# A change to a kernel

A Trainium2 kernel in raw Bass for eight cores. Each change is traced through the code before it is run; then its result is given, and at the end why.

## The inputs

From the reference program:

~~~python
kernel_name = 'mk_audio_tower_d1_tok_audfeat1024_r4_edd173'
~~~

The reference program's inputs, by name, type and shape, before any split over the cores:

~~~text
x: float32 [128, 250, 256]
L0_tok_w: float32 [256, 256]
L0_attn_time_maa_x: float32 [256]
L0_attn_time_maa_wkvrg: float32 [5, 256]
L0_attn_tm_w1: float32 [256, 160]
L0_attn_tm_w2: float32 [5, 32, 256]
L0_attn_time_decay: float32 [256]
L0_attn_td_w1: float32 [256, 64]
L0_attn_td_w2: float32 [64, 256]
L0_attn_time_faaaa: float32 [16, 16]
L0_attn_Wr: float32 [256, 256]
L0_attn_Wk: float32 [256, 256]
L0_attn_Wv: float32 [256, 256]
L0_attn_Wg: float32 [256, 256]
L0_attn_Wo: float32 [256, 256]
L0_attn_ln_w: float32 [256]
L0_attn_ln_b: float32 [256]
L0_ffn_combine_weights: float32 [2048, 8]
L0_ffn_top_idx: int32 [512, 8]
L0_ffn_W1: float32 [8, 256, 1024]
L0_ffn_b1: float32 [8, 1024]
L0_ffn_W2: float32 [8, 1024, 256]
L0_ffn_b2: float32 [8, 256]
~~~

## The kernel

This version passes the check below. Parts that the changes do not touch are left out, as marked.

~~~python
from contextlib import ExitStack
import concourse.bass as bass
from concourse import mybir
F32 = mybir.dt.float32
I32 = mybir.dt.int32
BF16 = mybir.dt.bfloat16
ALU = mybir.AluOpType
ACT = mybir.ActivationFunctionType
AX_X = mybir.AxisListType.X
P = 128
C = 256
NC = C // P
T = 125
B = 128
NCORES = 8
BL = B // NCORES
EPS = 1e-5
SIZES = (4, 4, 4, 4)
NG = len(SIZES)
assert sum(SIZES) == BL
STARTS = tuple(sum(SIZES[:g]) * T for g in range(NG))
GB = max(SIZES)
GT = GB * T
K = 16
HEADS = P // K
LORA = 32
NMIX = 5
DW = 64
UNITS = NC * K
BATCH = 4
BATCHES = UNITS // BATCH
QUAD = 32
VREP_RING, RING, RS_RING = 4, 4, 10
PADS, MADE = 3, 6
E, CAP, FF, NTOK = 8, 512, 1024, 2048
NF = FF // P
TPE = CAP // P
NQ = E * NF
HID_RING, H_BANKS = 4, 2
EARLY = 5
MOE = "moe"
MSEQ = -(-NTOK // T)
MFULL = MSEQ // NCORES
MT = MFULL * T + NTOK - (MSEQ - 1) * T
MTILES = -(-MT // P)
PLACES = 104
PASSES = -(-MT // PLACES)
assert PLACES <= P
assert MSEQ == NCORES * MFULL + 1 and MT <= STARTS[NG - 2]
COL = {"maa_x": 0, "maa": NC, "decay": NC * 6, "u": NC * 7, "ln_w": NC * 8, "ln_b": NC * 9}
NPAR = NC * 10
AHEAD_SLOT = {"tok0": 17, "tok1": 18, "mean": 21, "var": 25}
AHEAD_STEP = {"diff": 10, "gate": 20, "cent": 23, "xn": 28, "sx": 28, "xxx": 30}
SOONER = {1: 8}
FRONT_SLOT = {"m": 0, "m4": 1, "td": 6, "ww0": 8, "ww1": 8, "k0": 10, "k1": 11, "v0": 13, "v1": 14, "r0": 15, "r1": 16,
              "g0": 22, "g1": 23,
              **{f"delta{f}{c}": (3, 5, 7, 9, 12)[f] for f in range(NMIX) for c in range(NC)}}
RUK_SLOT = {"ruk0": 24, "ruk1": 26}
SCAN_SLOT = {"var0": 27}
TAIL_SLOT = {"var1": 9, "out0": 18, "out1": 20}
TAKE_0, TAKE_1 = 23, 7
YLAG = 5
FRONT_BANKS, TAIL_BANKS = 5, 1
NORM_WALK, FIRST_STEP_WALK, STEP_LAG = NG, NG + 1, -2
NORM_SLOT = {"mean": 2, "var": 7, "turn0": 14, "turn1": 15, "turn2": 16}
GATHER_AT, TAKE_STEP, SCATTER_AT, LISTS_STEP = 1, 2, 4, 1
MATCH_STEP = 5
LAYER_LAG = 2
STEPS, STEP_SLOTS = 1, 1
def walks():
    def at(g):
        return g if 0 <= g < NG else None
    return [(at(s + 1), at(s), at(s - 1), at(s - 2)) for s in range(-1, NG + 3)]
def steps_of(n, u):
    at = (n - FIRST_STEP_WALK) * UNITS + u - STEP_LAG
    return [q for q in range(at * STEPS // STEP_SLOTS, (at + 1) * STEPS // STEP_SLOTS) if 0 <= q < NQ]
def ahead_at(step, g):
    return (AHEAD_SLOT | AHEAD_STEP)[step] - SOONER.get(g, 0)
def pe_uses(kind):
    uses = []
# ... lines 81 to 88 left out
    if kind == "tail":
        for n in range(len(walks())):
            for u in range(UNITS):
                for q in steps_of(n, u):
                    e, step = divmod(q, NF)
# ... lines 94 to 101 left out
FRONT_TURN = {(use, g): n for n, (_, _, use, g) in enumerate(pe_uses("front"))}
TAIL_TURN = {(use, g): n for n, (_, _, use, g) in enumerate(pe_uses("tail"))}
def value_of(u):
    return u % BATCH * (K // BATCH) + u % K // BATCH
def lora_rows(f):
    first = f * LORA if f < NMIX - 1 else (f - 1) * LORA
    return slice(first, first + LORA)
def wait(eng, sem, value):
    if value > 0:
        eng.wait_ge(sem, value)
def tower(nc, d):
    with ExitStack() as ctx:
        def sb(name, shape, dt=F32):
            return ctx.enter_context(nc.sbuf_tensor(name, shape, dt))
        def ps(name):
            return ctx.enter_context(nc.psum_tensor(name, [P, 512], F32))
        def sem(name):
            return ctx.enter_context(nc.semaphore(name))
# ... lines 120 to 132 left out
        ahead_buf = sb("ahead_buf", [P, 6 * NC * GT])
        def ahead_part(first, chunks):
            return ahead_buf[:, first * GT:(first + chunks) * GT].rearrange("p (c n) -> p c n", n=GT)
        x_in = ahead_part(0, 2 * NC)
# ... lines 137 to 142 left out
        xn = sb("xn", [P, NC, GB, T + 1])
        sx = sb("sx", [P, NC, GT])
        m_buf = sb("m_buf", [P, 3 * GT])
# ... lines 146 to 148 left out
        w_s = sb("w_s", [P, 2, NC, GB, T])
        k_s = sb("k_s", [P, 2, NC, GT])
        r_s = sb("r_s", [P, 2, NC, GB, T])
        v_f = sb("v_f", [P, 2, NC, GT])
        gate = sb("gate", [P, 2, NC, GT])
        y_now = sb("y_now", [P, 2, NC, GT])
        vrep = sb("vrep", [P, VREP_RING, GT])
# ... lines 156 to 161 left out
        slots = sb("slots", [P, P])
        slot_col = sb("slot_col", [P, 1])
        b1 = sb("b1", [P, E, NF])
        b2 = sb("b2", [E, C])
        h_moe = sb("h_moe", [P, NC, MT])
        idx = sb("idx", [P, E * TPE], I32)
        idx_f = sb("idx_f", [P, E * TPE])
        row_of = sb("row_of", [P, E, E], BF16)
        pos8 = sb("pos8", [E, MT])
        scale8 = sb("scale8", [E, MT])
        pos_t = sb("pos_t", [P, MTILES, E])
        most8 = sb("most8", [E, 1])
        most = sb("most", [1, 1])
        overflow = sb("overflow", [1, 1], I32)
        x_rows = sb("x_rows", [P, MTILES, C])
        flat_f = x_f[:].rearrange("p f c n -> p (f c n)")
        same = flat_f[:, 0:E * TPE * MT // 2].bitcast(BF16).rearrange("p (t n) -> p t n", n=MT)
        flat_gate = gate[:].rearrange("p a c n -> p (a c n)")
        ids = flat_gate[:, 0:MT]
        own_w, present, places, ones8 = (flat_gate[0:E, (n + 1) * MT:(n + 2) * MT] for n in range(4))
        w2 = ahead_buf[:, 0:2 * NF * C].rearrange("p (s n c) -> p s n c", s=2, n=NF)
        moe_cent, moe_sq, moe_xn = (ahead_buf[:, 2 * NF * C + n * NC * MT:2 * NF * C + (n + 1) * NC * MT]
                                    .rearrange("p (c n) -> p c n", n=MT) for n in range(3))
        scale_wide, pos_wide = (t.rearrange("p s n -> p (s n)").rearrange("p (s n) -> p s n", s=2)
                                for t in (moe_cent, moe_sq))
        w1 = flat_f[:, 0:2 * NC * FF].rearrange("p (s c f) -> p s c f", s=2, c=NC)
        hid = flat_f[:, 2 * NC * FF:2 * NC * FF + HID_RING * PLACES].rearrange("p (s n) -> p s n", s=HID_RING)
        x_got = m_buf[:, 0:2 * NC * PLACES].rearrange("p (s n) -> p s n", s=2)
        o_rows = m_buf[:, 2 * C:4 * C].rearrange("p (s n) -> p s n", s=2)
        pick = sx[:].rearrange("p c n -> p (c n)")[:, 0:2 * MTILES * PLACES] \
            .rearrange("p (s j n) -> p s j n", s=2, j=MTILES)
        spread = xn[:].rearrange("p c b t -> p (c b t)")[:, 0:2 * MT].rearrange("p (s n) -> p s n", s=2)
        front_bank = [ps(f"front{n}") for n in range(FRONT_BANKS)]
        tail_bank = [ps(f"tail{n}") for n in range(TAIL_BANKS)]
        y_ps = ps("y_ps")
        kv = ps("kv")
        h_banks, o_bank, sum_banks = front_bank[0:H_BANKS], front_bank[2], front_bank[3:5]
        params_ready = sem("params_ready")
        lists_ready = sem("lists_ready")
        biases_ready = sem("biases_ready")
        picks_made = sem("picks_made")
        same_ready = sem("same_ready")
        counted = sem("counted")
        count_step = sem("count_step")
        pos_ready = sem("pos_ready")
        turned = sem("turned")
        turned_read = sem("turned_read")
        flag_ready = sem("flag_ready")
        moe_squared = sem("moe_squared")
# ... lines 211 to 215 left out
        h_filled = sem("h_filled")
        hid_ready = sem("hid_ready")
        hid_used = sem("hid_used")
        o_ready = sem("o_ready")
        lists_wide = [sem(f"lists_wide{n}") for n in range(2)]
        spread_made = sem("spread_made")
        outputs_padded = sem("outputs_padded")
        scattered = sem("scattered")
        places_moved = sem("places_moved")
        moe_summed = sem("moe_summed")
# ... lines 226 to 232 left out
        w_v_ready = sem("w_v_ready")
        front_filled = [sem(f"front_filled{n}") for n in range(FRONT_BANKS)]
        front_read = [sem(f"front_read{n}") for n in range(FRONT_BANKS)]
        tail_filled = [sem(f"tail_filled{n}") for n in range(TAIL_BANKS)]
        tail_read = [sem(f"tail_read{n}") for n in range(TAIL_BANKS)]
        x_loaded = sem("x_loaded")
        diff_ready = sem("diff_ready")
        gated = sem("gated")
        h_ready = sem("h_ready")
        res_ready = sem("res_ready")
        squared = sem("squared")
        rstd_ready = sem("rstd_ready")
        xn_ready = sem("xn_ready")
        sx_ready = sem("sx_ready")
        xxx_ready = sem("xxx_ready")
        xf_ready = sem("xf_ready")
        xw_ready = sem("xw_ready")
        decay_ready = sem("decay_ready")
        r_copied = sem("r_copied")
        vrep_loaded = [sem(f"vrep_loaded{n}") for n in range(VREP_RING)]
        kv_ready = sem("kv_ready")
        v_stored = [[sem(f"v_stored{n}{c}") for c in range(NC)] for n in range(2)]
        scanned = sem("scanned")
        rs_ready = sem("rs_ready")
        y_part = sem("y_part")
        y_read = sem("y_read")
        y_squared = sem("y_squared")
        yrstd_ready = sem("yrstd_ready")
        yn_ready = sem("yn_ready")
        affine_ready = sem("affine_ready")
        z_ready = sem("z_ready")
        stored = sem("stored")
        x_dram = d["x"].rearrange("a (c p) n -> p (a c) n", p=P)
        out_dram = d["out"].rearrange("(c p) n -> p c n", p=P)
        def place(use, g):
            if (use, g) in FRONT_TURN:
                turn, n = divmod(FRONT_TURN[use, g], FRONT_BANKS)
                return front_bank[n], turn, front_filled[n], front_read[n]
            turn, n = divmod(TAIL_TURN[use, g], TAIL_BANKS)
            return tail_bank[n], turn, tail_filled[n], tail_read[n]
        def bank_of(use, g):
            return place(use, g)[0]
        def read_sem(use, g):
            return place(use, g)[3]
        def free(eng, use, g):
            _, turn, _, read = place(use, g)
            wait(eng, read, turn)
        def filled(eng, use, g):
            _, turn, fill, _ = place(use, g)
            wait(eng, fill, turn + 1)
        def was_read(eng, use, g):
            _, turn, _, read = place(use, g)
            wait(eng, read, turn + 1)
        def cols(g):
            return MT if g == MOE else SIZES[g] * T
        def by_seq(ap):
            return ap.rearrange("p (b t) -> p b t", t=T)
        def moe_cols(g):
            return min(max(MT - STARTS[g], 0), cols(g))
        def stores(count):
            return sum(moe_cols(g) < cols(g) for g in range(max(count, 0)))
        w1_dram = d["W1"].rearrange("e (c p) f -> e p c f", p=P)
        w2_dram = d["W2"].rearrange("e (n p) c -> e p n c", p=P)
        def rows_of(j):
            return min(P, MT - j * P)
        def load_w1(eng, e):
            eng.dma_start(w1[:, e % 2], w1_dram[e % E]).then_inc(w_loaded[e % 2], 16)
        def load_w2(eng, e):
            eng.dma_start(w2[:, e % 2], w2_dram[e % E]).then_inc(w_loaded[e % 2], 16)
        def load_lists(eng, e):
            for wide, source in ((scale_wide, scale8), (pos_wide, pos8)):
                eng.dma_start(wide[:, e % 2, :],
                              source[e % E:e % E + 1, :].unsqueeze(1).to_broadcast([1, P, MT])) \
                    .then_inc(lists_wide[e % 2], 16)
        def if_overflow(engine):
            engine.wait_ge(flag_ready, 1)
            return engine.If(engine.value_load(overflow[0:1, 0:1], min_val=0, max_val=1) > 0)
        block = ctx.enter_context(nc.Block())
        def each_slot(eng_slot):
            for n, stages in enumerate(walks()):
                for u in range(UNITS):
                    eng_slot(n, u, *stages)
        def load_x(eng, g):
            eng.dma_start(x_in[:, :, 0:cols(g)], x_dram[:, :, STARTS[g]:STARTS[g] + cols(g)]).then_inc(x_loaded, 16)
        def load_square(eng, tile, name, done):
            eng.dma_start(tile[:], d[name].rearrange("(c p) n -> p c n", p=P)).then_inc(done, 16)
        SMALL = 1 + NMIX + 2 + 4
        def make_diff(engine, g):
            engine.tensor_tensor(diff[:, :, 0:cols(g)], x_in[:, 0:NC, 0:cols(g)], x_in[:, NC:2 * NC, 0:cols(g)],
                                 ALU.subtract).then_inc(diff_ready, 1)
        def make_sx(engine, g):
            for c in range(NC):
                last = engine.tensor_tensor(by_seq(sx[:, c, 0:cols(g)]), xn[:, c, 0:SIZES[g], 0:T],
                                            xn[:, c, 0:SIZES[g], 1:T + 1], ALU.subtract)
            last.then_inc(sx_ready, 1)
        @block.sync
        def _(sp):
# ... lines 330 to 342 left out
            sp.dma_start(slots[:], d["slots"]).then_inc(biases_ready, 16)
            sp.dma_start(slot_col[:], d["slot_col"]).then_inc(biases_ready, 16)
            sp.dma_start(b1[:], d["b1"].rearrange("p (e n) -> p e n", e=E)).then_inc(biases_ready, 16)
            sp.dma_start(b2[:], d["b2"]).then_inc(biases_ready, 16)
            def spread_values(u, g):
                c, v = u // K, value_of(u)
                if u % K == 0:
                    sp.wait_ge(v_stored[g % 2][c], 16 * (g // 2 + 1))
                wait(sp, kv_ready, g * UNITS + u - VREP_RING + 1)
                rows = d["v_rows"][g % 2, c, v * HEADS:(v + 1) * HEADS, 0:cols(g)]
                sp.dma_start(vrep[:, u % VREP_RING, 0:cols(g)], rows.unsqueeze(0).to_broadcast([K, HEADS, cols(g)])) \
                    .then_inc(vrep_loaded[u % VREP_RING], 16)
            def slot(n, u, ahead, front, scan, tail):
                if scan is not None:
                    spread_values(u, scan)
                if n == NORM_WALK and u == 8:
                    sp.wait_ge(xn_ready, NG)
                    sp.wait_ge(res_ready, NG)
                    filled(sp, "m4", NG - 1)
                    for e in range(2):
# ... lines 363 to 379 left out
            sp.wait_ge(moe_summed, NC)
            sp.dma_start(out_dram[:, :, 0:MT], h_moe[:]).then_inc(moe_stored, 16)
            sp.wait_ge(moe_stored, 16)
        @block.tensor
        def _(pe):
            pe.wait_ge(made, MADE)
            pe.wait_ge(tok_ready, 16)
            def dense(use, g, weights, moving):
                bank, _, fill, _ = place(use, g)
                free(pe, use, g)
                for i in range(NC):
                    last = nc.tensor.matmul(bank[:, 0:cols(g)], weights(i), moving(i)[:, 0:cols(g)],
                                            start=(i == 0), stop=(i == NC - 1))
                last.then_inc(fill, 1)
            def single(use, g, weights, moving):
                bank, _, fill, _ = place(use, g)
                free(pe, use, g)
                nc.tensor.matmul(bank[:, 0:cols(g)], weights, moving[:, 0:cols(g)], start=True, stop=True) \
                    .then_inc(fill, 1)
            def choose_rows():
                pe.wait_ge(picks_made, E + 1)
                for t in range(E * TPE):
                    if t % TPE == 0:
                        pe.wait_ge(same_ready, t // TPE + 1)
                    last = nc.tensor.matmul(y_ps[0:E, 0:MT], row_of[:, t // TPE, :], same[:, t, :],
                                            start=(t == 0), stop=(t == E * TPE - 1))
                last.then_inc(counted, 1)
            def turn_places():
                pe.wait_ge(pos_ready, 1)
                for j in range(MTILES):
                    rows = slice(j * P, j * P + rows_of(j))
                    nc.tensor.transpose(y_ps[0:rows_of(j), j * E:(j + 1) * E], pos8[:, rows], ident[0:E, 0:E])
                at = MTILES * E
                nc.tensor.transpose(y_ps[0:1, at:at + E], most8[:], ident[0:E, 0:E]).then_inc(turned, 1)
            def norm_use(use, g):
                bank, _, fill, _ = place(use, g)
# ... lines 416 to 421 left out
                elif use == "var":
                    pe.wait_ge(moe_squared, 1)
                    dense(use, g, lambda i: mean_w[:], lambda i: moe_sq[:, i, :])
                else:
                    j = int(use[-1])
                    pe.wait_ge(moe_xn_ready, 1)
                    free(pe, use, g)
                    for i in range(NC):
                        last = nc.tensor.transpose(bank[0:rows_of(j), i * P:(i + 1) * P],
                                                   moe_xn[:, i, j * P:j * P + rows_of(j)], ident[:])
                    last.then_inc(fill, 1)
            def gather(e):
                pe.wait_ge(pick_ready, e + 1)
                if e == 0:
                    for j in range(MTILES):
                        was_read(pe, f"turn{j}", MOE)
                bank, _, fill, _ = place(f"gather{e}", MOE)
                free(pe, f"gather{e}", MOE)
                for i in range(NC):
                    for j in range(MTILES):
                        last = nc.tensor.matmul(bank[:, i * PLACES:(i + 1) * PLACES], x_rows[:, j, i * P:(i + 1) * P],
                                                pick[:, e % 2, j, :], start=(j == 0), stop=(j == MTILES - 1))
                last.then_inc(fill, 1)
            def first_layer(q):
                e, n = divmod(q, NF)
                if n == 0:
                    pe.wait_ge(w_loaded[e % 2], 32 * (e // 2 + 1))
                    was_read(pe, f"gather{e}", MOE)
                wait(pe, hid_ready, q - H_BANKS + 1)
                for i in range(NC):
                    last = nc.tensor.matmul(h_banks[q % H_BANKS][:, 0:PLACES], w1[:, e % 2, i, n * P:(n + 1) * P],
                                            x_got[:, e % 2, i * PLACES:(i + 1) * PLACES],
                                            start=(i == 0), stop=(i == NC - 1))
                last.then_inc(h_filled, 1)
            def second_layer(q):
                e, n = divmod(q, NF)
                pe.wait_ge(hid_ready, q + 1)
                if n == 0:
                    wait(pe, o_ready, e)
                nc.tensor.matmul(o_bank[0:PLACES, 0:C], hid[:, q % HID_RING, :], w2[:, e % 2, n, :],
                                 start=(n == 0), stop=(n == NF - 1)).then_inc(hid_used, 1)
            def scatter(e):
                if e == 0:
                    pe.wait_ge(biases_ready, 16 * 4)
                    for c in range(NC):
                        nc.tensor.matmul(sum_banks[c][:, 0:MT], b2[:, c * P:(c + 1) * P], scale8[:], start=True,
                                         stop=False, skip_group_check=True)
                pe.wait_ge(o_ready, e + 1)
                pe.wait_ge(spread_made, e + 1)
                for c in range(NC):
                    last = nc.tensor.matmul(sum_banks[c][:, 0:MT], o_rows[:, e % 2, c * P:(c + 1) * P],
                                            spread[:, e % 2, :], start=False, stop=True, skip_group_check=True)
                last.then_inc(scattered, 1)
            def expert_step(q):
                e, n = divmod(q, NF)
                if q == 0:
                    gather(0)
                first_layer(q)
                if n == GATHER_AT and e + 1 < E:
                    gather(e + 1)
                if q >= LAYER_LAG:
                    second_layer(q - LAYER_LAG)
                if n == SCATTER_AT and e > 0:
                    scatter(e - 1)
                if q == NQ - 1:
                    for late in range(NQ - LAYER_LAG, NQ):
                        second_layer(late)
                    scatter(e)
            def front_use(use, g):
                chunk = int(use[-1]) if use[-1].isdigit() else 0
                out = slice(chunk * P, (chunk + 1) * P)
                if use in ("tok0", "tok1"):
                    wait(pe, diff_ready, g + 1)
                    dense(use, g, lambda i: w_tok[:, i, out], lambda i: diff[:, i, :])
                elif use == "mean":
                    wait(pe, h_ready, g + 1)
                    dense(use, g, lambda i: mean_w[:], lambda i: h2[:, i, :])
# ... lines 499 to 501 left out
                elif use in ("m", "m4"):
                    if g == 0 and use == "m":
                        pe.wait_ge(small_ready, 16 * SMALL)
                    wait(pe, xxx_ready, (g + 1) * NC)
                    first = 0 if use == "m" else LORA
                    dense(use, g, lambda i: tm_w1[:, i, first:first + P], lambda i: sq_xxx[:, i, :])
                elif use.startswith("delta"):
                    f = int(use[-2])
                    was_read(pe, "m" if f < NMIX - 1 else "m4", g)
                    single(use, g, tm_w2[:, f, out], m_a if f < NMIX - 1 else m_b)
                elif use == "td":
                    wait(pe, xw_ready, g + 1)
# ... lines 514 to 525 left out
            def tail_use(use, g):
                c = int(use[-1])
                if use in ("ruk0", "ruk1"):
                    was_read(pe, f"r{c}", g)
                    single(use, g, head_u[:, c, :], rk[:, c, :])
                elif use in ("var0", "var1"):
                    wait(pe, y_squared, g * NC + c + 1)
                    single(use, g, head_mean[:], y_sq[:, c, :])
                else:
                    wait(pe, z_ready, g * NC + NC)
                    dense(use, g, lambda i: w_o[:, i, c * P:(c + 1) * P], lambda i: y[:, g % 2, i, :])
            def sum_keys(b, g):
                c, j = divmod(b, K // BATCH)
                wait(pe, rs_ready, g * UNITS + (b + 1) * BATCH)
                if j == 0:
                    wait(pe, y_read, g * NC + c)
                for q in range(BATCH):
                    u = b * BATCH + q
                    last = nc.tensor.matmul(y_ps[q * QUAD:(q + 1) * QUAD, 0:cols(g)], value_sum[:, j, :],
                                            rs[:, (g * UNITS + u) % RS_RING, 0:cols(g)], start=(j == 0),
                                            stop=(j == K // BATCH - 1))
                last.then_inc(y_part, 1)
# ... lines 548 to 579 left out
        def _(dve):
# ... lines 581 to 588 left out
            nc.vector.memset(state[:, :, 0:1], 0.0).then_inc(made, 1)
            nc.vector.memset(xn[:, :, :, 0:1], 0.0).then_inc(made, 1)
            def set_up():
                dve.wait_ge(small_ready, 16 * SMALL)
# ... lines 593 to 604 left out
                last.then_inc(w_v_ready, 1)
            def compare_lists(first, last_expert):
                if first == 0:
                    dve.wait_ge(lists_ready, 16 * 4)
                    nc.vector.tensor_copy(idx_f[:], idx[:]).then_inc(count_step, 1)
                    dve.wait_ge(count_step, 1)
                for t in range(first * TPE, last_expert * TPE):
                    last = nc.vector.tensor_scalar(same[:, t, :], ids, idx_f[:, t:t + 1], None, ALU.is_equal)
                    if t % TPE == TPE - 1:
                        last.then_inc(same_ready, 1)
            def place_rows():
                dve.wait_ge(counted, 1)
                count = y_ps[0:E, 0:MT]
                nc.vector.memset(ones8, 1.0).then_inc(count_step, 1)
                nc.vector.tensor_tensor(scale8[:], count, own_w, ALU.mult).then_inc(count_step, 1)
                nc.vector.tensor_scalar(present, count, 1.0, None, ALU.min).then_inc(count_step, 1)
                dve.wait_ge(count_step, 4)
                nc.vector.tensor_tensor_scan(places, ones8, present, 0.0, ALU.mult, ALU.add).then_inc(count_step, 1)
                dve.wait_ge(count_step, 5)
                nc.vector.tensor_tensor(places, places, present, ALU.mult).then_inc(count_step, 1)
                dve.wait_ge(count_step, 6)
                nc.vector.tensor_reduce(most8[:], places, AX_X, ALU.max)
                nc.vector.tensor_scalar(pos8[:], places, -1.0, None, ALU.add).then_inc(pos_ready, 1)
            def take_places():
                nc.vector.memset(pos_t[:], -1.0).then_inc(turned_read, 1)
                dve.wait_ge(turned, 1)
                dve.wait_ge(turned_read, 1)
                for j in range(MTILES):
                    rows = rows_of(j)
                    nc.vector.tensor_copy(pos_t[0:rows, j, :], y_ps[0:rows, j * E:(j + 1) * E])
                at = MTILES * E
                nc.vector.tensor_reduce(most[:], y_ps[0:1, at:at + E], AX_X, ALU.max).then_inc(turned_read, 1)
                dve.wait_ge(turned_read, 2)
                nc.vector.tensor_scalar(overflow[:], most[:], float(PLACES), None, ALU.is_gt).then_inc(flag_ready, 1)
            def make_pick(e):
                if e >= 2:
                    filled(dve, f"gather{e - 2}", MOE)
                for j in range(MTILES):
                    last = nc.vector.tensor_scalar(pick[:, e % 2, j, :], slots[:, 0:PLACES],
                                                   pos_t[:, j, e % E:e % E + 1], None,
                                                   ALU.is_equal)
                last.then_inc(pick_ready, 1)
            def make_spread(e):
                dve.wait_ge(lists_wide[e % 2], 32 * (e // 2 + 1))
                wait(dve, scattered, e - 1)
                nc.vector.scalar_tensor_tensor(spread[:, e % 2, :], pos_wide[:, e % 2, :], slot_col[:],
                                               scale_wide[:, e % 2, :], ALU.is_equal, ALU.mult) \
                    .then_inc(spread_made, 1)
            def expert_step(q):
                e, n = divmod(q, NF)
                if n == MATCH_STEP:
                    make_spread(e)
                    if e + 2 < E:
                        make_pick(e + 2)
            def multiply(u, g):
                c = u // K
                if u == 0:
                    was_read(dve, "k0", g)
                    was_read(dve, "k1", g)
                count = g * UNITS + u
                wait(dve, vrep_loaded[u % VREP_RING], 16 * (count // VREP_RING + 1))
                wait(dve, scanned, count)
                nc.vector.tensor_tensor(kv[:, 0:cols(g)], vrep[:, u % VREP_RING, 0:cols(g)],
                                        k_s[:, g % 2, c, 0:cols(g)], ALU.mult).then_inc(kv_ready, 1)
            def scan_unit(u, g):
                if u == 0:
                    wait(dve, decay_ready, g * NC + NC)
                wait(dve, kv_ready, g * UNITS + u + 1)
                wait(dve, rs_ready, g * UNITS + u + 1 - RING)
                w = w_s[:, g % 2, u // K, 0:SIZES[g]].rearrange("p b t -> p (b t)")
                nc.vector.tensor_tensor_scan(state[:, u % RING, 1:cols(g) + 1], w,
                                             kv[:, 0:cols(g)],
                                             0.0, ALU.mult, ALU.add).then_inc(scanned, 1)
            def take_y(c, g):
                wait(dve, y_part, g * BATCHES + (c + 1) * (K // BATCH))
                if g > 1:
                    filled(dve, "out1", g - 2)
                nc.vector.tensor_tensor(y[:, g % 2, c, 0:cols(g)], y_ps[:, 0:cols(g)], y_now[:, g % 2, c, 0:cols(g)],
                                        ALU.add).then_inc(y_read, 1)
            def normalise(c, g):
                wait(dve, yrstd_ready, g * NC + c + 1)
                nc.vector.tensor_tensor(y[:, g % 2, c, 0:cols(g)], y[:, g % 2, c, 0:cols(g)], y_sq[:, c, 0:cols(g)],
                                        ALU.mult).then_inc(yn_ready, 1)
            def slot(n, u, ahead, front, scan, tail):
                if u == 0 and front == 0:
# ... lines 690 to 700 left out
                if n == NORM_WALK and u == NORM_SLOT["mean"] + 2:
                    filled(dve, "mean", MOE)
                    filled(dve, "m4", NG - 1)
                    mean = bank_of("mean", MOE)[:, 0:MT].unsqueeze(1).to_broadcast([P, NC, MT])
                    nc.vector.tensor_tensor(moe_cent, h_moe[:], mean, ALU.subtract).then_inc(read_sem("mean", MOE), 1)
                if n == NORM_WALK and u == 12:
                    dve.wait_ge(moe_rstd_ready, 1)
                    for i in range(NC):
                        last = nc.vector.tensor_tensor(moe_xn[:, i, :], moe_cent[:, i, :], rstd[:, 0:MT], ALU.mult)
                    last.then_inc(moe_xn_ready, 1)
                if n == NORM_WALK and u == FRONT_SLOT["delta40"] + 12:
                    dve.wait_ge(biases_ready, 16 * 4)
                    for e in range(2):
                        make_pick(e)
                if n == FIRST_STEP_WALK and u == 0:
                    filled(dve, "ruk1", NG - 1)
                    nc.vector.memset(o_rows[P - QUAD:, :, :], 0.0).then_inc(outputs_padded, 1)
                for q in steps_of(n, u):
                    expert_step(q)
                if scan is not None:
                    multiply(u, scan)
                    scan_unit(u, scan)
                if scan is not None:
                    if u == TAKE_0:
                        take_y(0, scan)
                    if u == SCAN_SLOT["var0"] + 3:
                        normalise(0, scan)
                if tail is not None:
                    g = tail
# ... lines 730 to 733 left out
                    for c in range(NC):
                        if u == (3, TAIL_SLOT["var1"] + 6)[c]:
                            wait(dve, affine_ready, g * NC + c + 1)
                            was_read(dve, f"g{c}", g)
                            nc.vector.tensor_tensor(y[:, g % 2, c, 0:cols(g)], y[:, g % 2, c, 0:cols(g)],
                                                    gate[:, g % 2, c, 0:cols(g)], ALU.mult).then_inc(z_ready, 1)
                    for c in range(NC):
                        use = f"out{c}"
                        if u == TAIL_SLOT[use] + 1:
                            filled(dve, use, g)
                            wait(dve, res_ready, g + 1)
                            first = moe_cols(g)
                            if first:
                                last = nc.vector.tensor_tensor(
# ... lines 748 to 754 left out
                if front is not None:
# ... lines 756 to 775 left out
                    for c in range(NC):
# ... lines 777 to 783 left out
                        if u == RUK_SLOT[f"ruk{c}"] + 1:
# ... lines 785 to 787 left out
                            nc.vector.tensor_tensor(y_now[:, g % 2, c, 0:cols(g)], bank_of(use, g)[:, 0:cols(g)],
                                                    v_f[:, g % 2, c, 0:cols(g)], ALU.mult).then_inc(read_sem(use, g), 1)
                if ahead is not None:
                    g = ahead
                    if u == ahead_at("gate", g):
                        was_read(dve, "tok0", g)
                        was_read(dve, "tok1", g)
                        nc.vector.scalar_tensor_tensor(th[:, :, 0:cols(g)], th[:, :, 0:cols(g)], 1.0,
                                                       diff[:, :, 0:cols(g)], ALU.add, ALU.mult).then_inc(gated, 1)
                        wait(dve, gated, g + 1)
                        wait(dve, res_ready, g)
                        nc.vector.scalar_tensor_tensor(h2[:, :, 0:cols(g)], x_in[:, NC:2 * NC, 0:cols(g)], 2.0,
                                                       th[:, :, 0:cols(g)], ALU.mult, ALU.add).then_inc(h_ready, 1)
                    if u == ahead_at("cent", g):
                        filled(dve, "mean", g)
# ... lines 803 to 825 left out
            with if_overflow(nc.vector):
                for e in range(E, PASSES * E):
# ... lines 828 to 835 left out
                    make_spread(e)
                dve.wait_ge(scattered, PASSES * E)
            dve.wait_ge(scattered, E)
            for c in range(NC):
                nc.vector.tensor_tensor(h_moe[:, c, :], h_moe[:, c, :], sum_banks[c][:, 0:MT], ALU.add) \
                    .then_inc(moe_summed, 1)
        @block.gpsimd
        def _(pool):
# ... lines 844 to 849 left out
            def read_state(u, g):
                wait(pool, scanned, g * UNITS + u + 1)
                if u == 0:
                    wait(pool, r_copied, g * NC + NC)
                wait(pool, y_part, (g * UNITS + u - RS_RING) // BATCH + 1)
                r = r_s[:, g % 2, u // K, 0:SIZES[g]].rearrange("p b t -> p (b t)")
                nc.gpsimd.tensor_tensor(rs[:, (g * UNITS + u) % RS_RING, 0:cols(g)], r,
                                        state[:, u % RING, 0:cols(g)], ALU.mult) \
                    .then_inc(rs_ready, 1)
            def slot(n, u, ahead, front, scan, tail):
# ... lines 860 to 872 left out
                if front is not None:
                    g = front
                    for f in range(1, NMIX):
                        if u == FRONT_SLOT[f"delta{f}0"] + 2:
                            was_read(pool, f"delta{f}0", g)
                            was_read(pool, f"delta{f}1", g)
                            for c in range(NC):
                                last = nc.gpsimd.tensor_tensor(by_seq(x_f[:, f, c, 0:cols(g)]),
                                                               by_seq(x_f[:, f, c, 0:cols(g)]),
                                                               xn[:, c, 0:SIZES[g], 1:T + 1], ALU.add)
                            last.then_inc(xf_ready, 1)
            each_slot(slot)
        @block.scalar
        def _(act):
            def tanh_tables():
                nc.scalar.preload_act_table_set("silu_and_others")
# ... lines 889 to 893 left out
            act.dma_start(head_to_value[:], d["head_to_value"]).then_inc(small_ready, 16)
            act.dma_start(value_sum[:], d["value_sum"].rearrange("p (j m) -> p j m", m=QUAD)).then_inc(small_ready, 16)
            load_square(act, w_g, "Wg", big_ready)
            load_square(act, w_o, "Wo", big_ready)
            def exp_tables():
                nc.scalar.preload_act_table_set("natural_log_exp_and_others")
            act.wait_ge(made, MADE)
            def column(name, c):
                return params[:, COL[name] + c:COL[name] + c + 1]
            def inverse_root(out, use, g, eps, done, tables=False):
                if tables:
                    exp_tables()
                filled(act, use, g)
                nc.scalar.activation(out, bank_of(use, g)[:, 0:cols(g)], ACT.Ln, bias=eps[:]).then_inc(read_sem(use, g), 1)
                was_read(act, use, g)
                nc.scalar.activation(out, out, ACT.Exp, scale=-0.5).then_inc(done, 1)
            def square(c, g):
                wait(act, y_read, g * NC + c + 1)
                wait(act, yn_ready, (g - 1) * NC + c + 1)
                nc.scalar.activation(y_sq[:, c, 0:cols(g)], y[:, g % 2, c, 0:cols(g)], ACT.Square).then_inc(y_squared, 1)
            def take_rows(e):
                use = f"gather{e}"
                filled(act, use, MOE)
                if e >= 2:
                    act.wait_ge(h_filled, (e - 1) * NF)
                nc.scalar.copy(x_got[:, e % 2, :], bank_of(use, MOE)[:, 0:NC * PLACES]).then_inc(read_sem(use, MOE), 1)
            def take_outputs(e):
                act.wait_ge(hid_used, (e + 1) * NF)
                act.wait_ge(outputs_padded, 1)
                wait(act, scattered, e - 1)
                nc.scalar.copy(o_rows[0:PLACES, e % 2, :], o_bank[0:PLACES, 0:C]).then_inc(o_ready, 1)
            def gelu(q):
                e, n = divmod(q, NF)
                act.wait_ge(h_filled, q + 1)
                wait(act, hid_used, q - HID_RING + 1)
                nc.scalar.activation(hid[:, q % HID_RING, :], h_banks[q % H_BANKS][:, 0:PLACES], ACT.Gelu_apprx_tanh,
                                     bias=b1[:, e % E, n:n + 1]).then_inc(hid_ready, 1)
            def expert_step(q):
                e, n = divmod(q, NF)
                if q == 0:
                    act.wait_ge(biases_ready, 16 * 4)
                    take_rows(0)
                if n == TAKE_STEP and e > 0:
                    take_outputs(e - 1)
                gelu(q)
                if n == GATHER_AT + 1 and e + 1 < E:
                    take_rows(e + 1)
                if n == 0 and 0 < e < E - 1:
                    load_w1(act, e + 1)
                if n == TAKE_STEP and 0 < e < E - 1:
                    load_w2(act, e + 1)
                if q == NQ - 1:
                    take_outputs(e)
            def slot(n, u, ahead, front, scan, tail):
                if n == NORM_WALK and u == NORM_SLOT["mean"] + 3:
                    was_read(act, "mean", MOE)
                    nc.scalar.activation(moe_sq, moe_cent, ACT.Square).then_inc(moe_squared, 1)
                if n == NORM_WALK and u == 10:
                    inverse_root(rstd[:, 0:MT], "var", MOE, eps1, moe_rstd_ready)
                if n == NORM_WALK:
                    for j in range(MTILES):
                        use = f"turn{j}"
                        if u == NORM_SLOT[use] + 2:
                            act.wait_ge(rows_zeroed, 1)
                            filled(act, use, MOE)
                            nc.scalar.copy(x_rows[0:rows_of(j), j, :], bank_of(use, MOE)[0:rows_of(j), 0:C]) \
                                .then_inc(read_sem(use, MOE), 1)
                if n < FIRST_STEP_WALK:
                    exp_at = FRONT_SLOT["g1"] + 2 - SOONER.get(ahead, 0)
                    tanh_at = exp_at + 2 if ahead in SOONER else UNITS - 1
                    if (front is not None and u == FRONT_SLOT["td"] + 2) or u == exp_at:
                        exp_tables()
                    if (front is not None and u == FRONT_SLOT["ww0"] + 3) or u == tanh_at:
                        tanh_tables()
                if scan is not None:
                    g = scan
                    if u == TAKE_0:
                        square(0, g)
                    if u == SCAN_SLOT["var0"] + (n < FIRST_STEP_WALK):
                        inverse_root(y_sq[:, 0, 0:cols(g)], "var0", g, eps1, yrstd_ready,
                                     n >= FIRST_STEP_WALK)
                if tail is not None:
                    g = tail
                    if u == TAKE_1:
                        square(1, g)
                    if u == TAIL_SLOT["var1"] + (n < FIRST_STEP_WALK):
                        inverse_root(y_sq[:, 1, 0:cols(g)], "var1", g, eps1, yrstd_ready,
                                     n >= FIRST_STEP_WALK)
                    for c in range(NC):
# ... lines 983 to 986 left out
                    if u == TAIL_SLOT["out1"] + 3 and moe_cols(g) < cols(g):
                        was_read(act, "out0", g)
                        was_read(act, "out1", g)
                        first = moe_cols(g)
                        act.dma_start(out_dram[:, :, STARTS[g] + first:STARTS[g] + cols(g)],
                                      h_res[:, g % 3, :, first:cols(g)]).then_inc(stored, 16)
                for q in steps_of(n, u):
                    expert_step(q)
                if front is not None:
# ... lines 996 to 1001 left out
                    if u == FRONT_SLOT["ww0"] + 1:
                        wait(act, scanned, (g - 1) * UNITS)
                        for c in range(NC):
                            use = f"ww{c}"
# ... lines 1006 to 1013 left out
                    for c in range(NC):
                        use = f"k{c}"
                        if u == FRONT_SLOT[use] + 1:
                            wait(act, kv_ready, (g - 1) * UNITS)
                            filled(act, use, g)
                            nc.scalar.copy(k_s[:, g % 2, c, 0:cols(g)], bank_of(use, g)[:, 0:cols(g)]) \
                                .then_inc(read_sem(use, g), 1)
                        use = f"v{c}"
                        if u == FRONT_SLOT[use] + 1:
                            filled(act, use, g)
                            nc.scalar.copy(v_f[:, g % 2, c, 0:cols(g)], bank_of(use, g)[:, 0:cols(g)]) \
                                .then_inc(read_sem(use, g), 1)
                            wait(act, kv_ready, (g - 1) * UNITS)
                            was_read(act, use, g)
                            act.dma_start(d["v_rows"][g % 2, c, :, 0:cols(g)], v_f[:, g % 2, c, 0:cols(g)]) \
                                .then_inc(v_stored[g % 2][c], 16)
                        use = f"r{c}"
                        if u == FRONT_SLOT[use] + 1:
                            wait(act, rs_ready, (g - 1) * UNITS)
                            filled(act, use, g)
                            nc.scalar.copy(r_s[:, g % 2, c, 0:SIZES[g], 1:T],
# ... lines 1035 to 1063 left out
            with if_overflow(nc.scalar):
                for e in range(E, PASSES * E):
# ... lines 1066 to 1073 left out
                    take_outputs(e)
            act.wait_ge(stored, 16 * stores(NG))
def core_sequences():
    rest = list(range(MSEQ, B))
    cores = []
    for j in range(NCORES):
        own = list(range(j * MFULL, (j + 1) * MFULL)) + ([MSEQ - 1] if j == 0 else [])
        cores.append(own + [rest.pop(0) for _ in range(BL - len(own))])
    return cores
def kernel(**inputs):
# ... lines 1084 to 1086 left out
    def get(name):
        return np.asarray(inputs[name])
    def columns(a):
        return a.reshape(-1, P).T
# ... lines 1091 to 1133 left out
    d = {name[3:]: nc.dram_tensor(name, a.shape, mybir.dt.from_np(a.dtype), kind="ExternalInput").ap()
         for name, a in in_maps[0].items()}
    d["v_rows"] = nc.dram_tensor("v_rows", (2, NC, P, GT), F32, kind="Internal").ap()
    d["out"] = nc.dram_tensor("out", (C, BL * T), F32, kind="ExternalOutput").ap()
# ... lines 1138 to 1144 left out
~~~

## The check

Each version is built for the chip and then run in the instruction-level simulator with its race detector on. The run must end, and the outputs must be finite and agree with the reference within bounds. A version can fail by a data race, a semaphore race, a deadlock, NaN or inf, wrong values, a read of memory that it has not written, or a refusal by the build. The simulator fills memory that was never written with NaN and refuses most reads of bytes that still belong to an earlier tile.

## Change 1, to the kernel above

~~~diff
--- before.py
+++ after.py
@@ -36,7 +36,7 @@
 NF = FF // P
 TPE = CAP // P
 NQ = E * NF
-HID_RING, H_BANKS = 4, 2
+HID_RING, H_RING = 4, 4
 EARLY = 5
 MOE = "moe"
 MSEQ = -(-NTOK // T)
@@ -60,7 +60,7 @@
 TAIL_SLOT = {"var1": 9, "out0": 18, "out1": 20}
 TAKE_0, TAKE_1 = 23, 7
 YLAG = 5
-FRONT_BANKS, TAIL_BANKS = 5, 1
+FRONT_BANKS, TAIL_BANKS = 4, 1
 NORM_WALK, FIRST_STEP_WALK, STEP_LAG = NG, NG + 1, -2
 NORM_SLOT = {"mean": 2, "var": 7, "turn0": 14, "turn1": 15, "turn2": 16}
 GATHER_AT, TAKE_STEP, SCATTER_AT, LISTS_STEP = 1, 2, 4, 1
@@ -195,7 +195,10 @@
         tail_bank = [ps(f"tail{n}") for n in range(TAIL_BANKS)]
         y_ps = ps("y_ps")
         kv = ps("kv")
-        h_banks, o_bank, sum_banks = front_bank[0:H_BANKS], front_bank[2], front_bank[3:5]
+        k_ps = ps("k_ps")
+        h_bank, o_bank, sum_banks = front_bank[0], front_bank[1], front_bank[2:4]
+        def h_part(q):
+            return h_bank[:, q % H_RING * PLACES:(q % H_RING + 1) * PLACES]
         params_ready = sem("params_ready")
         lists_ready = sem("lists_ready")
         biases_ready = sem("biases_ready")
@@ -251,6 +254,7 @@
         r_copied = sem("r_copied")
         vrep_loaded = [sem(f"vrep_loaded{n}") for n in range(VREP_RING)]
         kv_ready = sem("kv_ready")
+        k_placed = sem("k_placed")
         v_stored = [[sem(f"v_stored{n}{c}") for c in range(NC)] for n in range(2)]
         scanned = sem("scanned")
         rs_ready = sem("rs_ready")
@@ -447,9 +451,9 @@
                 if n == 0:
                     pe.wait_ge(w_loaded[e % 2], 32 * (e // 2 + 1))
                     was_read(pe, f"gather{e}", MOE)
-                wait(pe, hid_ready, q - H_BANKS + 1)
+                wait(pe, hid_ready, q - H_RING + 1)
                 for i in range(NC):
-                    last = nc.tensor.matmul(h_banks[q % H_BANKS][:, 0:PLACES], w1[:, e % 2, i, n * P:(n + 1) * P],
+                    last = nc.tensor.matmul(h_part(q), w1[:, e % 2, i, n * P:(n + 1) * P],
                                             x_got[:, e % 2, i * PLACES:(i + 1) * PLACES],
                                             start=(i == 0), stop=(i == NC - 1))
                 last.then_inc(h_filled, 1)
@@ -664,8 +668,13 @@
                 count = g * UNITS + u
                 wait(dve, vrep_loaded[u % VREP_RING], 16 * (count // VREP_RING + 1))
                 wait(dve, scanned, count)
-                nc.vector.tensor_tensor(kv[:, 0:cols(g)], vrep[:, u % VREP_RING, 0:cols(g)],
-                                        k_s[:, g % 2, c, 0:cols(g)], ALU.mult).then_inc(kv_ready, 1)
+                if u % K == 0:
+                    keys = k_s[:, g % 2, c, 0:cols(g)]
+                else:
+                    wait(dve, k_placed, g * NC + c + 1)
+                    keys = k_ps[:, 0:cols(g)]
+                nc.vector.tensor_tensor(kv[:, 0:cols(g)], vrep[:, u % VREP_RING, 0:cols(g)], keys, ALU.mult) \
+                    .then_inc(kv_ready, 1)
             def scan_unit(u, g):
                 if u == 0:
                     wait(dve, decay_ready, g * NC + NC)
@@ -907,6 +916,10 @@
                 nc.scalar.activation(out, bank_of(use, g)[:, 0:cols(g)], ACT.Ln, bias=eps[:]).then_inc(read_sem(use, g), 1)
                 was_read(act, use, g)
                 nc.scalar.activation(out, out, ACT.Exp, scale=-0.5).then_inc(done, 1)
+            def place_keys(c, g):
+                was_read(act, f"k{c}", g)
+                wait(act, kv_ready, g * UNITS + c * K)
+                nc.scalar.copy(k_ps[:, 0:cols(g)], k_s[:, g % 2, c, 0:cols(g)]).then_inc(k_placed, 1)
             def square(c, g):
                 wait(act, y_read, g * NC + c + 1)
                 wait(act, yn_ready, (g - 1) * NC + c + 1)
@@ -926,7 +939,7 @@
                 e, n = divmod(q, NF)
                 act.wait_ge(h_filled, q + 1)
                 wait(act, hid_used, q - HID_RING + 1)
-                nc.scalar.activation(hid[:, q % HID_RING, :], h_banks[q % H_BANKS][:, 0:PLACES], ACT.Gelu_apprx_tanh,
+                nc.scalar.activation(hid[:, q % HID_RING, :], h_part(q), ACT.Gelu_apprx_tanh,
                                      bias=b1[:, e % E, n:n + 1]).then_inc(hid_ready, 1)
             def expert_step(q):
                 e, n = divmod(q, NF)
@@ -967,6 +980,8 @@
                         tanh_tables()
                 if scan is not None:
                     g = scan
+                    if u % K == 0:
+                        place_keys(u // K, g)
                     if u == TAKE_0:
                         square(0, g)
                     if u == SCAN_SLOT["var0"] + (n < FIRST_STEP_WALK):
~~~

### Trace

1. The diff, in order.
 - `HID_RING, H_RING = 4, 4`: `H_BANKS` goes, `H_RING` is 4.
 - `FRONT_BANKS` 5 to 4: touches `place`, `front_filled`, `front_read`.
 - `k_ps` is a new PSUM tensor. `h_bank` is `front_bank[0]`, `o_bank` is `front_bank[1]`, `sum_banks` is `front_bank[2:4]`. `h_part(q)` is a 104-column slice of one bank.
 - New semaphore `k_placed`.
 - `first_layer`: wait becomes `hid_ready, q - H_RING + 1`, output `h_part(q)`.
 - `multiply`: for u % 16 != 0 the keys come from `k_ps`, after a `k_placed` wait.
 - `place_keys` on ACT: copies `k_s` to `k_ps`.
 - `gelu` reads `h_part(q)`.
 - ACT `slot`: `place_keys(u // K, g)` at u = 0 and 16 of a scan.

2. PSUM space. Each `ps` is [P, 512] F32, 2048 bytes, one bank. Before: 5 + 1 + `y_ps` + `kv` = 8. After: 4 + 1 + `y_ps` + `kv` + `k_ps` = 8. All eight banks are used and none is exceeded. Four h parts take 4 * 104 = 416 columns, 1664 bytes of 2048, so a part never crosses a bank.

3. Operands. In `multiply` the inputs are `vrep` (SBUF) and `k_ps` (PSUM), the output `kv` (PSUM). The Trainium skill's PSUM page allows one PSUM tensor input per VectorE instruction; here there is exactly one. At u = 0 and 16 both inputs are in SBUF at partition 0, as before. ACT writes fp32 to PSUM, which is legal.

4. Is `k_ps` written before it is read? For g = 0: ACT at u = 0 does `was_read(act, "k0", 0)`, waits for `kv_ready` 0 (no wait), copies, and `k_placed` = 1. DVE u = 1 waits for 0*2+0+1 = 1. At u = 16 ACT waits for `kv_ready` 16, so multiplies 0 to 15 have finished; DVE u = 17 waits for `k_placed` 2. For g = 1, u = 0 ACT waits for 32, and DVE u = 1 waits for 3. For g = 3, c = 1: ACT waits for 112, DVE for 8. Writes and reads of `k_ps` strictly alternate, so neither old keys nor a shared bank access arises.

5. Can `k_s` be overwritten under the new ACT read? The copy for g waits for `kv_ready` (g-1)*32, which includes multiply 31 of g-2, itself after `k_placed` for both chunks of g-2. Ordered.

6. Does `place_keys` close a cycle? ACT at slot 16 waits for DVE multiply 15, from slot 15. That needs `vrep`, the scan of unit 14, and through `rs_ready` the pool's earlier products and PE's `y_part`. These visible producers lie in slots up to 15. At slot 0 of g, ACT waits for multiply 31 of g-1, which lies in the previous walk. No cycle on the printed lines.

7. Does a front ring of four block PE? Use k waits for the read of use k-4. Around slot 9 the order by slots is roughly ww0, ww1, delta30, delta31, then tok0 for the sooner group; tok0 needs ww0 read, which ACT does at `FRONT_SLOT["ww0"] + 1` = 9 once ww0 is filled, with no need of tok0. From slot 0: m, m4, delta00, delta01, then delta10 at 5 needs m read, and delta00 itself already needs that. The exact list is in `pe_uses`, left out in part; nothing printed shows a cycle.

8. Reuse of front banks by the experts. `steps_of` gives q = 0 at n = 4, u = 30. `first_layer(0)` has `was_read(pe, "gather0", MOE)`, an ACT increment behind ACT's earlier front reads. `sum_banks` are first written in `scatter(0)`. Which use comes last on bank 0 depends on left-out lines, so no finding here.

9. Accumulation in the h bank. The PSUM page says `first_mm` clears written bits over the whole bank, not data. Each part's two matmuls are adjacent on PE, whose matmuls complete in program order, so q's group is closed before q+1 opens. Completed parts keep their data. Is a part overwritten early? q = 4 writes part 0 and waits for `hid_ready` 1, the end of gelu(0). Byte ranges are safe.

10. Is the bank itself guarded? Parts 0 to 3 are all in `front_bank[0]`, partitions 0-127. Trace q = 0: PE fills part 0 and `h_filled` becomes 1. ACT `gelu(0)` waits for `h_filled` 1 and reads part 0. PE at q = 1: `wait(pe, hid_ready, 1 - 4 + 1)` is -2, so no wait. `second_layer` is skipped since q < 2. PE then writes columns 104 to 207 of the same bank, with nothing waiting for gelu(0).

11. Does `second_layer` supply the order in the middle? At q = 10 PE runs `first_layer(10)`, then `second_layer(8)`, which waits for `hid_ready` 9. `first_layer(11)` waits for 8. So only gelu(8) is known finished; gelu(9) and gelu(10) may be reading parts 1 and 2 while PE writes part 3. At q = 63 the wait is 60, and `second_layer(60)` from step 62 gives 61: gelu(61) and gelu(62) are still free to run. `w_loaded` and `was_read` waits occur only at n = 0 and do not order the other steps.

12. What did the old form do? `h_banks[q % 2]` with a wait of q - 1 meant gelu(q-2) had finished and gelu(q-1) read the other bank. At q = 1 the old write went to bank 1 beside a read of bank 0. Now both are in bank 0. The PSUM page states that a TensorE write and a ScalarE read on one bank and quadrant collide even at disjoint columns.

13. Forecast. The new key copy closes through `kv_ready` and `k_placed`, space fits, and the values by byte range would be right. The fault is the unordered PE write of `h_part(q+1)` against ACT's read of `h_part(q)` in one bank, starting at q = 0. It is expected as a bank conflict. The ring of four banks is a minor residual risk.

Verdict before the run: it fails with a data race (chance of passing: 9 in 100).

### Result

The version failed with a data race.

~~~text
PsumBankConflict: PSUM bank conflict (core 0): Activation READ(front0) and the earlier PE WRITE(front0) both use PSUM bank 0, partitions 0-31, and nothing orders them: the earlier instruction is PE instruction #333 and engine Activation is only synchronized with PE instructions through #331.
Prior Instruction I-1015 :  PE Matmult out=[dt.float32@front0_set+104:[[512, 128], [1, 104]]] in=[dt.float32@m_buf_set+104:[[1500, 128], [1, 104]], dt.float32@x_f_set+1152:[[5000, 128], [1, 128]]] start_tensor_calc=False stop_tensor_calc=True tile_size=(128, 128) tile_position=(0, 0)  update:S[h_filled]++1
Current Instruction I-4679 : ACT Activation wait:S[h_filled]>=1 out=[dt.float32@x_f_set+4096:[[5000, 128], [1, 104]]] in=[dt.float32@front0_set:[[512, 128], [1, 104]], dt.float32@b1_set:[[64, 128], [1, 1]], 1, 0] func=ActivationFunctionType.Gelu_apprx_tanh  update:S[hid_ready]++1
~~~

## Trying a fix

Step 10 found this fault. PE instruction #333 writes `h_part(1)` at `front0` column 104. `gelu(0)` reads `h_part(0)` from column 0 and knows PE only through #331, its `h_filled` count of 1. PE must wait for the previous gelu, whichever part it writes.

~~~diff
--- before.py
+++ after.py
@@ -452,5 +452,5 @@
                     pe.wait_ge(w_loaded[e % 2], 32 * (e // 2 + 1))
                     was_read(pe, f"gather{e}", MOE)
-                wait(pe, hid_ready, q - H_RING + 1)
+                wait(pe, hid_ready, q)
                 for i in range(NC):
                     last = nc.tensor.matmul(h_part(q), w1[:, e % 2, i, n * P:(n + 1) * P],
~~~

Waiting for `hid_ready` q puts the read of part q-1 before the write of part q, while `h_filled` q+1 orders the next read. The four parts and all eight banks stay. `gelu(q-1)` needs `hid_used` q-4, already supplied by `second_layer` in step q-2, so no cycle shows. The tighter wait could meet a dependency in left-out slot lines, and the first conflict may hide one in the renumbered front banks; both seem unlikely. Chance of passing: 87 in 100.

The patched version passed the check.

The pass confirms that the patched wait orders each hidden tile's write after the previous gelu, in the simulator only, not on a chip. It cures the fault. It gives up the overlap of `first_layer(q)` with `gelu(q-1)`, so the four parts let PE run no further ahead than one would. The forecast's "step q-2" is false: `second_layer(q-5)` brings `hid_used` to q-4 in step q-3. No other printed place needs mending.

## Why change 1 failed

The PSUM page of the Trainium skill gives the rule that the message applies: a TensorE write beside a ScalarE read in one bank and quadrant collides even at disjoint columns. Before the change, `h_banks[q % H_BANKS]` put neighbouring tiles in two banks, so the only gelu that might still run read the other one. If the two overlap on a chip, the run completes with status 1004, and a colliding read mostly gets wrong data (not run).

The trace in hindsight. The forecast was right, and by the real cause; steps 10 and 12 decided it. Recounted, 4 * 104 = 416 columns and 1664 bytes hold, as do the waits of step 4.

Step 11 is false in one point: at q = 10, `second_layer(8)` has n = 0 and also does `wait(pe, o_ready, e)` with e = 1. ACT raises that count in `take_outputs(0)`, which it issues after gelu(9) and before gelu(10). So gelu(9) has finished before PE starts `first_layer(11)`; gelu(10) has too, since in the same slot PE first emits `var1` of group 2, whose `free` waits for `take_rows(2)`, which ACT issues after gelu(10). The step's conclusion, that `second_layer` does not close the gap, still holds.

Steps 7 and 8 rested partly on left-out lines. The patched version keeps `FRONT_BANKS` at 4, the `k_ps` copy, and `h_bank`, `o_bank` and `sum_banks` in the front banks. Its pass shows that in the simulator the shorter front ring, the key copy of steps 4 to 6 and the experts' reuse of those banks are sound. Which use comes last on bank 0 still depends on lines not printed.

To carry over. When a ring of PSUM banks becomes a ring of slices within one bank, check that each TensorE write is ordered, before or after, against every other engine's read or write of any slice of that bank in the same quadrant, and not only of its own slice.
